# A change to a kernel

A Trainium2 kernel in raw Bass. Each change is traced through the code before it is run; then its result is given, and at the end why.

## The inputs

From the reference program:

~~~python
kernel_name = 'mk_gnn_resnorm_d4_gnn_r32_8bfa0f'
~~~

The reference program's inputs, by name, type and shape:

~~~text
x: float32 [3125, 64]
src: int32 [103125]
dst: int32 [103125]
edge_attr_32: float32 [103125, 32]
edge_weight: float32 [103125]
edge_weight1: float32 [103125, 1]
L0_gnn_W1: float32 [129, 64]
L0_gnn_b1: float32 [64]
L0_gnn_W2: float32 [64, 64]
L0_gnn_b2: float32 [64]
L1_gnn_We: float32 [32, 64]
L1_gnn_be: float32 [64]
L1_gnn_W1: float32 [64, 64]
L1_gnn_b1: float32 [64]
L1_gnn_W2: float32 [64, 64]
L1_gnn_b2: float32 [64]
L1_gnn_eps_gin: float32 []
L1_gnn_gamma: float32 [64]
L1_gnn_beta: float32 [64]
L2_gnn_layer_weights: float32 [4]
~~~

## The kernel

This version passes the check below. Parts that the changes do not touch are left out, as marked.

~~~python
from contextlib import ExitStack
import numpy as np
import concourse.bass as bass
from concourse import mybir
N, F, E, ED = 3125, 64, 103125, 32
P = 128
NB = -(-N // P)
NP = NB * P
SBE = 8 * P
NSB = -(-E // SBE)
EP = NSB * SBE
NT = EP // P
NCODE = NSB + 1
NROW = 16 * -(-NSB // 16)
EPL = NROW * SBE
WIN = 6
STEP = 5
PW = 3
PAIR = 16
LEAD = 4
CH = 512
NCH = N // CH
LASTW = 64
NCOL = NCH * CH + LASTW
NPAIR = NCOL // PAIR
NWIN = PW * NPAIR
TPW = 2
PT = PW * TPW
WE = TPW * P
WQ = NWIN // 6
RES = 9
# ... lines 32 to 38 stand in the diff
TURN_AT = 5
WTS, WTS1, WTSQ = 16 * 3, 16 * 3, 16 * 4
HALF = 96
EPS = 1e-5
ALPHA = 0.1
K2, K3 = 3, 10
KTOT = K2 + K3
CORDER = [0, NCH] + list(range(1, NCH))
NPOS = NCH + 1
NPIECE = NCH * NPC
TINY = float(np.finfo(np.float32).tiny)
C_ALL = 6
C_ACC = 7
V_DST, V_MIN, V_OVER, V_BASE, V_REL, V_CODE, V_WORST = 1, 2, 3, 6, 8, 14, 15
B_NEXT, B_MIN, B_DST, B_WORST, B_EW, B_HI = 1, 2, 3, 4, 5, 6
L_HOLDS, L_ROW0, L_LOW, L_ROWS = 3, 4, 19, 21
WARM = 12
PER, SLICES, PARTS = 5 * P, 5, 3
GT = 2
TILES = ((6, 7), (6, 7))
PER2 = len(TILES[0]) + len(TILES[1])
TABW = PARTS * NB * F // 2
# ... lines 61 to 71 left out
def build(nc, x, src, dst, eattr, ew, ew1, W1_0, b1_0, W2_0, b2_0, We, be, W1_1, b1_1, W2_1, b2_1,
          eps_gin, gamma, beta, lw, xt, src_cols, out):
    f32, i32, bf16 = mybir.dt.float32, mybir.dt.int32, mybir.dt.bfloat16
    ALU, ACT, AX = mybir.AluOpType, mybir.ActivationFunctionType, mybir.AxisListType.X
    ds = bass.ds
    ctx = ExitStack()
    with ctx:
        def sem(name):
            return ctx.enter_context(nc.semaphore(name))
        WORDS = 53200
        arena = ctx.enter_context(nc.sbuf_tensor("arena", [P, WORDS], f32))
        top = [0]
        def take(words):
            at = top[0]
            top[0] += words
            assert top[0] <= WORDS, (top[0], WORDS)
            return at
        def at(start, *shape, parts=P, part0=0):
            n = int(np.prod(shape))
            ap = arena[part0:part0 + parts, start:start + n]
            if len(shape) == 2:
                ap = ap.rearrange("p (a b) -> p a b", b=shape[1])
            if len(shape) == 3:
                ap = ap.rearrange("p (a b c) -> p a b c", b=shape[1], c=shape[2])
            return ap
        o_wres = take(RES * NCOL)
# ... lines 98 to 123 stand in the diff
        o_stage = take(2 * STR * QC)
# ... lines 125 to 131 stand in the diff
        o_rel = take(NSB * 8)
        o_ew = take(NSB * 8)
        o_wrec = take(2 * PT * 4)
        o_base = take(NSB)
        o_idx = take(2 * 8)
        o_lorow = take(NWIN)
        xa = at(o_xa, NB, F)
        aggT = at(o_agg, NP)
        stage = at(o_stage, 2, STR, QC)
        alo = at(o_alo, 2, PT, P)
        outer = at(o_outer, 2, PT, NB * WIN)
        X = at(o_tab, TABW).bitcast(bf16).rearrange("p (a s r f) -> p a s r f", a=SLICES, s=PARTS, f=F)
        SOH = at(o_tab + TABW, GT * SLICES * P // 2).bitcast(bf16).rearrange("p (z a e) -> p z a e", z=GT, e=P)
        codes = at(o_tab + TABW + GT * SLICES * P // 2, 2, GT, P)
# ... lines 146 to 152 stand in the diff
        EAT = at(o_oht, 2, 256)
        WEBD = at(o_qd, 256)
        rel = at(o_rel, NSB * 8)
        ewall = at(o_ew, NSB, 8)
        ewflat = at(o_ew, NSB * 8)
        wrec = at(o_wrec, 2, PT, 4)
        base_row = at(o_base, NSB, parts=1).bitcast(i32)
        idx = at(o_idx, 2, 8).bitcast(i32)
        lo_row = at(o_lorow, NWIN, parts=1).bitcast(i32)
        idxall = at(take(NCODE * 8), NCODE * 8).bitcast(i32)
        t = [o_wres]
        def tmp(words):
            a = t[0]
            t[0] += words
            assert t[0] <= o_iota
            return a
        dstN = at(tmp(SBE), SBE, parts=NROW).bitcast(i32)
        srcN = at(tmp(SBE), SBE, parts=NROW).bitcast(i32)
        ewN = at(tmp(SBE), SBE, parts=NROW)
        ew1N = at(tmp(SBE), SBE, parts=NSB)
        srcI = [at(tmp(SBE), SBE, parts=NROW).bitcast(i32) for _ in range(2)]
        rec = at(tmp(4 * SBE), SBE, 4, parts=NROW)
        dstF = at(tmp(SBE), SBE, parts=NROW)
        dstC = at(tmp(SBE), SBE, parts=NSB)
        bits = at(tmp(SBE), SBE, parts=NSB)
        over = at(tmp(6), 6, parts=NSB)
        bminD = at(tmp(NSB), NSB, parts=NSB)
        bB = at(tmp(NSB), NSB)
        starts = at(tmp(NWIN), NWIN, parts=NSB)
        above = at(tmp(NWIN), NWIN, parts=NSB)
        holds = at(tmp(NWIN), NWIN, parts=NSB)
        edges = at(tmp(2), 2, parts=NSB)
        below = at(tmp(CH), CH, parts=WQ)
        lohi = at(tmp(30), 30, parts=WQ)
# ... lines 187 to 190 left out
        srcT = at(tmp(GT * P), GT, P, parts=NCODE)
        hiT = at(tmp(GT * P), GT, P, parts=NCODE)
        codeT = at(tmp(GT * P), GT, P, parts=NCODE)
        iotaW = at(o_stage, NP)
        genB = [at(o_alo, NCOL), at(o_g, NCOL)]
        genA = [at(o_g + NCOL + P * b, P) for b in range(2)]
        genrec = at(o_tab, NT, 4)
        assert NCOL <= o_tab - o_alo and NCOL + 2 * P <= o_ew - o_g
# ... lines 199 to 212 left out
        o_l1 = o_g
        w1n = at(o_l1, F, parts=F)
        w2n = at(o_l1 + F, HALF, parts=F + 1)
        b1n = at(o_l1 + F + HALF, 1, parts=F)
# ... lines 217 to 221 left out
        x2 = at(take(NB * F), NB, F)
        assert o_lo == o_xa
        o_ring = take(RING * PIECE * CH)
        ring = at(o_ring, RING, PIECE * CH)
        xs = [at(take(NB * F), NB, F) for _ in range(2)]
        comb = at(take(NB * F), NB, F)
        gb = at(take(NB * F), NB, F)
        accS = at(take(3 * CH), 3, CH)
        accL = at(take(P), P)
        post = at(take(4 * F), 4, F)
        nsc = at(take(12 * NB), 12, NB)
        lwt = at(take(16), 16)
        deg_str = at(take((NCH + 1) * STR), NCH + 1, STR)
        banks = [ctx.enter_context(nc.psum_tensor(f"bank{i}", [P, CH], f32)) for i in range(8)]
        psW = [banks[0][:, 0:NB * PAIR], banks[1][:, 0:NB * PAIR]]
        psPre = banks[2]
        psT = banks[4]
        psSeg = banks[5]
        iotaP = banks[7][:, P:2 * P]
        wcols = banks[7][:, 0:PW * WIN]
        dsel = banks[7][:, 32:32 + PT * WIN].rearrange("p (a b) -> p a b", b=WIN)
# ... lines 243 to 255 left out
        s.consts = sem("consts")
# ... lines 257 to 316 left out
        s.flag = sem("flag")
# ... lines 318 to 325 left out
        def layer_signals(layer):
# ... lines 327 to 333 left out
            r.seg = two(f"seg{layer}")
            r.agg = two(f"agg{layer}")
# ... lines 336 to 355 left out
        R = [layer_signals(0), layer_signals(1)]
# ... lines 357 to 359 left out
        def edge_loop(eng, layer, superblock, quarter_end=None, after=None):
            r = R[layer]
            lead = 0 if layer else LEAD
            for i in range(lead):
                superblock(r, i, i // 2, i % 2, None, None, None, None, None, True)
                if after:
                    after(i)
            with eng.Fori(0, NLOOP // 16) as u:
                for q in range(2):
                    with eng.Fori(0, 4) as m:
                        for b in range(2):
                            h = 8 * u + 4 * q + m + lead // 2
                            kh = 8 * u + 4 * q + m + layer * (NLOOP // 2)
                            superblock(r, 2 * h + b, h, b, 2 * kh + b, kh, q, 2 * m + b, u + layer * (NLOOP // 16), True)
                    if quarter_end:
                        quarter_end(2 * u + q + layer * (NLOOP // 8), q, u + layer * (NLOOP // 16))
            for i in range(lead + NLOOP, NSB):
                k = i + NLOOP
                if layer == 0 or k >= NPAIR:
                    k = None
                superblock(r, i, i // 2, i % 2, k, None if k is None else k // 2, None, i - NLOOP, None, i + 1 < NSB)
            if layer == 1 and quarter_end:
                quarter_end(NQ, None, None)
        def by_order(eng, general, ordered):
            is_bad = eng.value_load(flag, min_val=0, max_val=1)
            with eng.If(is_bad > 0):
                general()
            with eng.Else():
                ordered()
# ... lines 389 to 397 left out
        def fetched(h, b):
            return PER2 * h + b * len(TILES[0])
        def following(h, b):
            return (h, 1) if b == 0 else (h + 1, 0)
        def exists(r, i):
            return not isinstance(i, int) or i < (NCODE if r is R[0] else NSB)
# ... lines 404 to 410 left out
        def _(sp):
# ... lines 412 to 421 left out
            sp.wait_ge(s.flag, 1)
# ... lines 423 to 426 left out
            def superblock(r, i, h, b, k, kh, q, mb, qh, more):
                if exists(r, i + 1):
                    load_code(r, i + 1, 1 - b)
                if r is R[0]:
# ... lines 431 to 433 left out
                    for half in range(2):
                        sp.dma_start(QD[(SPAN + 1) * half:(SPAN + 1) * half + SPAN, b, F * half:F * half + F],
                                     d_q[ds(base, SPAN), :]).then_inc(r.qd[b], 16)
# ... lines 437 to 439 left out
                if k is not None:
                    sp.wait_ge(s.low_v, L_ROWS)
                    sp.wait_ge(s.st_rec, 16)
                    for w in range(PW):
                        lo = sp.value_load(lo_row[0:1, ds(PW * k + w, 1)], min_val=0, max_val=EP - WE)
# ... lines 445 to 452 left out
            def ordered0():
                sp.dma_start(codes[:, 0, :, :].rearrange("p z e -> p (z e)"), d_code[0:1, :].to_broadcast([P, GT * P])).then_inc(R[0].code[0], 16)
                edge_loop(sp, 0, superblock)
# ... lines 456 to 458 left out
            def general(r):
                with sp.Fori(0, NSB) as i:
                    sp.wait_ge(r.m_agg, (NCH + 1) * i + 1)
                    sp.dma_start(idx[:, 0, :], rows(src, i)).then_inc(r.m_ld, 16)
                    sp.dma_start(idx[:, 1, :], rows(dst, i)).then_inc(r.m_ld, 16)
                    if r is R[1]:
                        sp.dma_start(EAT[:, 0, :], eattr[:, ds(256 * i, 256)]).then_inc(r.m_ld, 16)
                sp.wait_ge(r.m_agg, (NCH + 1) * NSB + 1)
            def general0():
# ... lines 468 to 477 left out
                general(R[0])
            by_order(sp, general0, ordered0)
# ... lines 480 to 483 left out
            def ordered1():
                sp.dma_start(codes[:, 0, :, :].rearrange("p z e -> p (z e)"), d_code[0:1, :].to_broadcast([P, GT * P])).then_inc(R[1].code[0], 16)
                edge_loop(sp, 1, superblock)
            by_order(sp, lambda: general(R[1]), ordered1)
# ... lines 488 to 526 left out
                    sp.dma_start(out[(NB - 1) * P:N, :], x2[0:N - (NB - 1) * P, NB - 1, :]).then_inc(s.st_out, 16)
            sp.wait_ge(s.st_out, 16 * NPOS)
        @block.gpsimd
        def _(pool):
            g = nc.gpsimd
            g.memset(ident, 0.0).then_inc(s.ident, 1)
            pool.wait_ge(s.ident, 1)
            g.affine_select(out=ident, in_=ident, compare_op=ALU.not_equal, fill=1.0, base=0,
                            pattern=[[-1, P]], channel_multiplier=1).then_inc(s.ident, 1)
            g.memset(ones, 1.0).then_inc(s.ident, 1)
            pool.wait_ge(s.ident, 3)
            g.memset(xT[F:F + 1, :], 1.0).then_inc(s.clear, 1)
            pool.wait_ge(s.clear, 2)
            g.iota(iota, pattern=[[1, P]], base=0, channel_multiplier=0, allow_small_or_imprecise_dtypes=True).then_inc(s.consts, 1)
            pool.wait_ge(s.ld_dst, 16)
            g.tensor_scalar(dstC, dstN[0:NSB, :], float(N - 1), None, ALU.min).then_inc(s.dst_c, 1)
            g.memset(at(o_qd, 2, P), 0.0).then_inc(s.clear, 1)
            g.iota(first, pattern=[[PAIR, 2], [STEP, PW]], base=0, channel_multiplier=2 * PAIR, allow_small_or_imprecise_dtypes=True).then_inc(s.consts, 1)
            g.iota(starts, pattern=[[PAIR, NPAIR], [STEP, PW]], base=0, channel_multiplier=0, allow_small_or_imprecise_dtypes=True).then_inc(s.consts, 1)
            g.iota(qtab0, pattern=[[P, SLICES]], base=0, channel_multiplier=1, allow_small_or_imprecise_dtypes=True).then_inc(s.consts, 1)
            g.iota(wcols0, pattern=[[STEP, PW], [1, WIN]], base=-PAIR, channel_multiplier=0, allow_small_or_imprecise_dtypes=True).then_inc(s.consts, 1)
            g.memset(aggT, 0.0).then_inc(s.consts, 1)
# ... lines 549 to 555 stand in the diff
                                         bass.IndirectOffsetOnAxis(ap=idx[:, b, j:j + 1], axis=0)).then_inc(r.g[b], 16)
            pool.wait_ge(s.flag, 1)
            def general(r):
                with pool.Fori(0, NSB) as i:
                    pool.wait_ge(r.m_ld, 16 * (2 if r is R[0] else 3) * (i + 1))
                    pool.wait_ge(r.m_dst, i + 1)
                    pool.nop(nofuse=True)
                    for j in range(8):
                        g.indirect_dma_start(G[:, 0, j, 0:F], None, d_p if r is R[0] else d_t1,
                                             bass.IndirectOffsetOnAxis(ap=idx[:, 0, j:j + 1], axis=0)).then_inc(r.m_g, 16)
                    if r is R[0]:
                        for j in range(8):
                            g.indirect_dma_start(G[:, 1, j, 0:F], None, d_q,
                                                 bass.IndirectOffsetOnAxis(ap=idx[:, 1, j:j + 1], axis=0)).then_inc(r.m_g, 16)
            def general0():
                pool.wait_ge(s.st_q, 32)
                g.iota(iotaW, pattern=[[1, NP]], base=0, channel_multiplier=0, allow_small_or_imprecise_dtypes=True).then_inc(s.gen_iota, 1)
                general(R[0])
# ... lines 574 to 580 stand in the diff
            d = nc.vector
            start_rings(v, [s.pair_v, [s.pair_step]] + [x for r in R for x in (r.agg, r.add, [r.m_agg, r.soh])])
            V_IN = [0]
            def prep(ins):
                V_IN[0] += 1
                ins.then_inc(s.prep_v, 1)
                v.wait_ge(s.prep_v, V_IN[0])
            d.memset(w1ab[F:F + 1, :], 0.0).then_inc(s.clear1, 1)
            d.memset(w2p, 0.0).then_inc(s.clear, 1)
            v.wait_ge(s.ld_dst, 16)
            prep(d.tensor_copy(dstF, dstN))
            assert V_IN[0] == V_DST
            v.wait_ge(s.ident, 3)
            line = dstF[0:NSB, :]
            prep(d.tensor_scalar(bminD, ident[0:NSB, 0:NSB], line[:, 0:1], None, ALU.mult))
            assert V_IN[0] == V_MIN
            nxt = banks[4][0:NSB, 128:128 + WE]
            last = SBE - WE
            def unsorted(to, later, shift, earlier, bits_):
                v.wait_ge(s.bad, to)
                d.scalar_tensor_tensor(bits_, later, float(-shift), earlier, ALU.add, ALU.is_lt,
                                       accum_out=over[:, to:to + 1]).then_inc(s.bad, 1)
# ... lines 603 to 605 left out
            unsorted(1, line[:, WE:SBE], WIN, dstC[:, 0:last], bits[:, 0:last])
            v.wait_ge(s.bc_t, B_NEXT)
            unsorted(2, nxt, WIN, dstC[:, last:SBE], bits[:, 0:WE])
            d.scalar_tensor_tensor(over[:, 3:4], nxt[:, 0:1], 0.0, dstC[:, SBE - 1:SBE], ALU.add, ALU.is_lt).then_inc(s.bad, 1)
            d.scalar_tensor_tensor(over[:, 4:5], line[:, 0:1], float(SPAN - 1), dstC[:, SBE - 1:SBE], ALU.add, ALU.is_lt).then_inc(s.bad, 1)
            v.wait_ge(s.bad, 5)
            prep(d.tensor_reduce(over[:, 5:6], over[:, 0:5], AX, ALU.max))
            assert V_IN[0] == V_OVER
            prep(d.tensor_copy(edges[:, 1:2], nxt[:, 0:1]))
            v.wait_ge(s.bc_t, B_MIN)
            prep(d.tensor_copy(base_row, banks[5][0:1, 0:NSB]))
            prep(d.tensor_copy(bB, banks[5][:, 0:NSB]))
            assert V_IN[0] == V_BASE
            v.wait_ge(s.bc_t, B_DST)
            for half in range(2):
                prep(d.tensor_tensor(rel.rearrange("p (i k) -> p k i", k=8)[:, 4 * half:4 * half + 4, :],
# ... lines 622 to 625 left out
            prep(d.tensor_copy(srcT, srcN[0:NCODE, :].rearrange("p (q k) -> p k q", k=8)[:, 8 - GT:8, :]))
            prep(d.tensor_scalar(hiT, srcT, float(PER), None, ALU.is_ge))
            for part in range(2, SLICES):
                prep(d.scalar_tensor_tensor(hiT, srcT, float(PER * part), hiT, ALU.is_ge, ALU.add))
            prep(d.scalar_tensor_tensor(codeT, hiT, float(-PER), srcT, ALU.mult, ALU.add))
            assert V_IN[0] == V_CODE
            v.wait_ge(s.bc_t, B_WORST)
            prep(d.tensor_reduce(worst, banks[7][0:1, 0:NSB], AX, ALU.max))
            assert V_IN[0] == V_WORST
            d.tensor_scalar(flag, worst, 0.0, None, ALU.is_gt).then_inc(s.flag, 1)
            v.wait_ge(s.flag, 1)
# ... lines 637 to 665 left out
                    low(d.scalar_tensor_tensor(lohi[:, 18:24], lohi[:, 0:6], float(SBE), lohi[:, 18:24], ALU.mult, ALU.add))
                    low(d.tensor_scalar(lohi[:, 24:30], lohi[:, 18:24], float(-SBE), float(EP - WE), ALU.add, ALU.min))
                    assert V_LOW[0] == L_LOW
                    v.wait_ge(s.low_t, 14)
                    for half in range(2):
                        low(d.tensor_copy(lo_row.rearrange("p (a q) -> p q a", q=6)[:, 3 * half:3 * half + 3, :],
                                          banks[half][0:1, 0:3 * WQ].rearrange("p (q a) -> p q a", a=WQ)))
                    assert V_LOW[0] == L_ROWS
            def halves(x_):
                return x_.rearrange("p (r a) f -> p r a f", a=SLICES)
            def part(z):
                return X[:, :, z, :, :].rearrange("p a r f -> p r a f")
            def rests(layer, whole, rest):
                v.wait_ge(s.tab, 5 * layer + 1)
                d.tensor_tensor(halves(rest), halves(whole), part(0), ALU.subtract).then_inc(s.tab, 1)
                v.wait_ge(s.tab, 5 * layer + 3)
                d.tensor_tensor(halves(rest), halves(rest), part(1), ALU.subtract).then_inc(s.tab, 1)
            rests(0, PQ[:, :, 0:F], rest0)
            v.wait_ge(s.consts, C_ALL)
            def one_hots(r, i, h, b):
                v.wait_ge(r.seg[b], h + 1)
# ... lines 687 to 693 stand in the diff
                n = len(TILES[b])
# ... lines 695 to 700 stand in the diff
                                           ALU.is_equal, ALU.mult).then_inc(r.sel, 1)
                for z, tile in enumerate(TILES[b]):
                    v.wait_ge(r.sel, 2 * fetched(h, b) + z + 1)
                    d.tensor_reduce(G[:, b, tile, 0:F], psY[z].rearrange("p r f -> p f r"), AX, ALU.add).then_inc(r.sel, 1)
            def pair_low(k, kh, b):
                v.wait_ge(s.wrec[b], 16 * PW * (kh + 1))
                v.wait_ge(s.pair_t[b], kh + 1)
                w_ = wrec[:, b]
                bc = lambda f, n: w_[:, :, f:f + 1].to_broadcast([P, PT, n])
                hp, bp = following(kh, b)
                v.wait_ge(s.pair_v[bp], hp + 1)
                v.wait_ge(s.pair_step, 5 * k + 1)
                d.tensor_scalar(wcols, wcols, float(PAIR), None, ALU.add).then_inc(s.pair_step, 1)
                d.tensor_tensor(alo[:, b], bc(0, P), iotaP.unsqueeze(1).to_broadcast([P, PT, P]), ALU.is_equal).then_inc(s.pair_step, 1)
                d.tensor_tensor(hi1, bc(1, NB), iotaP[:, 0:NB].unsqueeze(1).to_broadcast([P, PT, NB]), ALU.is_equal).then_inc(s.pair_step, 1)
            def pair_outer(k, kh, b):
                w_ = wrec[:, b]
                bc = lambda f, n: w_[:, :, f:f + 1].to_broadcast([P, PT, n])
                v.wait_ge(s.pair_step, 5 * k + 1 + 1)
                d.tensor_tensor(dsel.rearrange("p (w t) j -> p w t j", w=PW),
                                w_[:, :, 2:3].rearrange("p (w t) o -> p w t o", w=PW).to_broadcast([P, PW, TPW, WIN]),
                                wcols.rearrange("p (w j) -> p w j", w=PW).unsqueeze(2).to_broadcast([P, PW, TPW, WIN]),
                                ALU.is_equal).then_inc(s.pair_step, 1)
                v.wait_ge(s.pair_step, 5 * k + 4 + 1)
                d.tensor_tensor(dsel, dsel, bc(3, WIN), ALU.mult).then_inc(s.pair_step, 1)
                v.wait_ge(s.pair_step, 5 * k + 5 + 1)
                d.tensor_tensor(outer[:, b].rearrange("p t (c j) -> p t c j", j=WIN),
                                hi1.unsqueeze(3).to_broadcast([P, PT, NB, WIN]),
                                dsel.unsqueeze(2).to_broadcast([P, PT, NB, WIN]), ALU.mult).then_inc(s.pair_v[b], 1)
            def superblock(r, i, h, b, k, kh, q, mb, qh, more):
                base = v.value_load(base_row[0:1, ds(i, 1)], min_val=0, max_val=N - 1)
                if k is not None:
                    pair_low(k, kh, b)
# ... lines 734 to 741 stand in the diff
                if k is not None:
                    pair_outer(k, kh, b)
                if more:
                    select(r, i + 1, hn, bn)
                v.wait_ge(r.seg[b], h + 1 + 1)
                v.wait_ge(r.agg[bn], hn + 1)
                cols = aggT[0:F + 1, ds(base, SPAN)]
                d.tensor_tensor(cols, psSeg[0:F + 1, 64 * b:64 * b + SPAN], cols, ALU.add).then_inc(r.agg[b], 1)
                if exists(r, i + 2):
                    source_one_hot(r, h + 1, b)
            def ordered0():
# ... lines 753 to 759 stand in the diff
                source_one_hot(R[0], 0, 0)
                select(R[0], 0, 0, 0)
                source_one_hot(R[0], 0, 1)
                edge_loop(v, 0, superblock, None, after)
            def gen_block(n, resident):
                steps = 2 * NT + 1
                v.wait_ge(s.gen_step, steps * n + 1)
                d.tensor_scalar(gen_n, gen_n, 1.0, None, ALU.add).then_inc(s.gen_step, 1)
                with v.Fori(0, NT // 2) as h:
                    for b in range(2):
                        v.wait_ge(s.gen_mm[b], NT // 2 * n + h + 1)
                        d.tensor_tensor(genB[b], iotaW[:, 0:NCOL], genrec[:, ds(2 * h + b, 1), 2].to_broadcast([P, NCOL]),
                                        ALU.is_equal).then_inc(s.gen_op[b], 1)
                        v.wait_ge(s.gen_step, steps * n + 4 * h + (2 * b + 2))
                        d.tensor_copy(gen_cur[b], genrec[:, ds(2 * h + b, 1), :].rearrange("p o f -> p (o f)")).then_inc(s.gen_step, 1)
                        v.wait_ge(s.gen_step, steps * n + 4 * h + (2 * b + 3))
                        d.scalar_tensor_tensor(gen_wn[b], gen_cur[b][:, 1:2], gen_n, gen_cur[b][:, 3:4], ALU.is_equal, ALU.mult).then_inc(s.gen_step, 1)
                        v.wait_ge(s.gen_step, steps * n + 4 * h + (2 * b + 4))
                        d.tensor_scalar(genA[b], iota, gen_cur[b][:, 0:1], gen_wn[b], ALU.is_equal, ALU.mult).then_inc(s.gen_op[b], 1)
            def general(r):
                steps = 5 if r is R[0] else 3
                with v.Fori(0, NSB) as i:
                    v.wait_ge(r.m_ld, 16 * (2 if r is R[0] else 3) * (i + 1))
                    v.wait_ge(r.m_agg, (NCH + 1) * i + 1)
                    d.tensor_copy(dcol, idx[:, 1, :]).then_inc(r.m_step, 1)
                    d.tensor_copy(wcol, ewflat[:, ds(8 * i, 8)]).then_inc(r.m_step, 1)
                    d.tensor_scalar(idx[:, 1, :], idx[:, 1, :], NP - 1, None, ALU.min).then_inc(r.m_dst, 1)
                    v.wait_ge(r.m_g, P * (2 if r is R[0] else 1) * (i + 1))
                    g0, g1 = G[:, 0, :, 0:F], G[:, 1, :, 0:F]
                    if r is R[0]:
                        d.tensor_tensor(g0, g0, g1, ALU.add).then_inc(r.m_step, 1)
                        v.wait_ge(r.m_step, steps * i + 3)
                        d.tensor_tensor(g1, w1c.unsqueeze(1).to_broadcast([P, 8, F]), wcol.unsqueeze(2).to_broadcast([P, 8, F]), ALU.mult).then_inc(r.m_step, 1)
                        v.wait_ge(r.m_step, steps * i + 4)
                        d.tensor_tensor(g0, g0, g1, ALU.add).then_inc(r.m_step, 1)
                    else:
                        v.wait_ge(r.m_pre, i + 1)
                        d.tensor_tensor(g0, psPre.rearrange("p (k f) -> p k f", f=F), g0, ALU.add).then_inc(r.m_step, 1)
                    v.wait_ge(r.m_step, steps * i + steps)
                    d.tensor_scalar(g0, g0, 0.0, None, ALU.max).then_inc(r.m_msg, 1)
                    def chunk(c, w_):
                        for k in range(8):
                            v.wait_ge(r.m_mm[k % 2], 4 * (NCH + 1) * i + 4 * c + (k // 2 + 1))
                            d.tensor_tensor(genOH[k % 2][:, 0:w_], iotaW[:, ds(CH * c, w_)], dcol[:, k:k + 1].to_broadcast([P, w_]),
                                            ALU.is_equal).then_inc(r.m_oh[k % 2], 1)
                        for b in range(2):
                            v.wait_ge(r.m_mm[b], 4 * (NCH + 1) * i + 4 * c + 5)
                        v.wait_ge(r.m_agg, (NCH + 1) * i + c + 1)
                        d.tensor_tensor(aggT[:, ds(CH * c, w_)], psSeg[:, 0:w_], aggT[:, ds(CH * c, w_)], ALU.add).then_inc(r.m_agg, 1)
                    chunks(v, chunk)
                v.wait_ge(r.m_agg, (NCH + 1) * NSB + 1)
            def general0():
# ... lines 812 to 823 left out
                general(R[0])
            v.wait_ge(s.ew_c, 2)
            by_order(v, general0, ordered0)
# ... lines 827 to 857 left out
            def ordered1():
                one_hots(R[1], 0, 0, 0)
                source_one_hot(R[1], 0, 0)
                select(R[1], 0, 0, 0)
                source_one_hot(R[1], 0, 1)
                edge_loop(v, 1, superblock)
            by_order(v, lambda: general(R[1]), ordered1)
# ... lines 865 to 937 left out
            def post_chunks(k, old, new, steps):
                for t_, c in enumerate(CORDER):
# ... lines 940 to 945 left out
                    if t_ or not isinstance(k, int) or k:
                        v.wait_ge(s.comb_v if steps is step2 else s.xs_v, NPOS * k + t_)
                    if steps is step2:
# ... lines 949 to 1026 left out
        def _(act):
# ... lines 1028 to 1030 left out
            act.dma_start(w1ab[0:F, 0:F], W1_0[0:F, :]).then_inc(s.ld_wts1, 16)
            act.dma_start(w1ab[0:F, F:P], W1_0[F:2 * F, :]).then_inc(s.ld_wts1, 16)
            act.wait_ge(s.clear1, 1)
            act.dma_start(w1ab[F:F + 1, F:P], b1_0.rearrange("(o f) -> o f", o=1)).then_inc(s.ld_wts1, 16)
            act.wait_ge(s.clear, 3)
            for b in range(2):
                for half in range(2):
                    row = (SPAN + 1) * half + SPAN
# ... lines 1039 to 1041 left out
            for q in range(2):
                act.dma_start(first2[0:1, q:q + 1], lw[0:1].rearrange("(o k) -> o k", o=1)).then_inc(s.stg[q], 16)
# ... lines 1044 to 1057 left out
                a.activation(ewall.rearrange("p i k -> p k i")[:, 4 * half:4 * half + 4, :],
                             banks[2 + half][:, 0:4 * NSB].rearrange("p (k i) -> p k i", i=NSB), ACT.Copy).then_inc(s.ew_c, 1)
            act.wait_ge(s.bc_t, B_HI)
            a.activation(hiS, banks[5][:, 0:GT * NSB].rearrange("p (z i) -> p z i", z=GT), ACT.Copy).then_inc(s.hi_c, 1)
            def casts(layer, rest):
                act.wait_ge(s.tab, 5 * layer + 2)
                cast(1, rest)
                if layer == 0:
                    store_q(16, NB)
                act.wait_ge(s.tab, 5 * layer + 4)
                cast(2, rest)
            casts(0, rest0)
            act.wait_ge(s.prep_v, V_DST)
            a.activation(rec[:, :, 2], dstF, ACT.Copy).then_inc(s.rec_c, 1)
            act.wait_ge(s.ld_ew, 16)
            a.activation(rec[:, :, 3], ewN, ACT.Copy).then_inc(s.rec_c, 1)
            act.dma_start(xa, x.rearrange("(a p) f -> p a f", p=P)).then_inc(s.ld_x, 16)
            act.dma_start(beB, be.rearrange("(o f) -> o f", o=1).to_broadcast([P, F])).then_inc(s.ld_wts, 16)
            def product_copy(r, h, b):
                act.wait_ge(r.tr[b], h + 1 + 1)
                act.wait_ge(r.pre[b], h + 1)
                a.activation(OHT[:, b, :], psT[0:2 * (SPAN + 1), :], ACT.Copy).then_inc(r.trc[b], 1)
# ... lines 1080 to 1090 stand in the diff
                if k is not None:
                    act.wait_ge(s.pair_t[b], kh + 1 + 1)
                    prod = psW[b].rearrange("p (c j) -> p c j", j=PAIR)
                    if q is not None:
                        act.wait_ge(s.stg[q], 16 * qh + 16)
                        a.activation(Wres[:, :, ds(PAIR * k, PAIR)], prod[:, 0:RES, :], ACT.Copy).then_inc(s.pair_e[b], 1)
                        a.activation(stage[:, q, :, ds(PAIR * mb, PAIR)], prod[:, RES:NB, :], ACT.Copy).then_inc(s.pair_e[b], 1)
                    else:
                        a.activation(Wres[:, :, PAIR * k:PAIR * k + PAIR], prod[:, 0:RES, :], ACT.Copy).then_inc(s.pair_e[b], 1)
                        a.activation(W6[:, :, PAIR * mb:PAIR * mb + PAIR], prod[:, RES:NB, :], ACT.Copy).then_inc(s.pair_e[b], 1)
            def quarter_end(Q, q, qh):
                if q is None:
                    return
                act.wait_ge(s.pair_e[0], 8 * Q + 8 + 1)
                act.wait_ge(s.pair_e[1], 8 * Q + 8 + 1)
                act.dma_start(d_w[:, ds(Q, 1), :, :].rearrange("p o a e -> p o (a e)"),
                              stage[:, q:q + 1, :, :].rearrange("p o a e -> p o (a e)")).then_inc(s.stg[q], 16)
            def norm(v_sem, v_at, y, tmp_, sc, a_sem):
                act.wait_ge(v_sem, v_at)
                a.activation(tmp_, y, ACT.Square).then_inc(a_sem, 1)
                act.wait_ge(v_sem, v_at + 2)
                a.activation(sc[:, 4, :], sc[:, 3, :], ACT.Sqrt).then_inc(a_sem, 1)
# ... lines 1113 to 1117 left out
            def ordered(layer):
                act.wait_ge(s.ld_idx, 16)
                for b in range(2):
                    indices(R[layer], b, b)
                if layer == 0:
                    product_copy(R[layer], 0, 0)
                edge_loop(act, layer, superblock, quarter_end, None if layer else after)
# ... lines 1125 to 1145 left out
            act.wait_ge(s.flag, 1)
            by_order(act, general0, lambda: ordered(0))
# ... lines 1148 to 1152 left out
            by_order(act, lambda: act.nop(nofuse=True), lambda: ordered(1))
# ... lines 1154 to 1212 left out
        def _(pe):
            t = nc.tensor
            start_rings(pe, [s.pair_t, s.gen_mm] + [x for r in R for x in ((r.pre, r.tr, r.seg, r.m_mm) if r is R[0] else (r.pre, r.seg, r.m_mm))])
# ... lines 1216 to 1222 left out
            def by_edge(bank, rows_, sem_):
                for k in range(8):
                    last = t.transpose(banks[bank + k // 4][:, NSB * (k % 4):NSB * (k % 4) + NSB],
                                       rows_.rearrange("p (q k) -> p k q", k=8)[:, k, :], ident[0:NSB, 0:NSB])
# ... lines 1227 to 1231 left out
            for g4 in range(7):
                if g4 >= 2:
                    pe.wait_ge(s.pq_c, g4 - 1)
                for n in range(4 * g4, min(4 * g4 + 4, NB)):
                    last = t.matmul(banks[2 + g4 % 2][:, P * (n % 4):P * (n % 4) + P], xT[0:F + 1, P * n:P * n + P],
                                    w1ab[0:F + 1, :], start=True, stop=True)
# ... lines 1238 to 1248 left out
            def transposes(r, h, b):
                hp, bp = (h, 1) if b == 0 else (h + 1, 0)
                pe.wait_ge(r.oh[b], 2 * h + 2)
                for j in range(4):
                    last = t.transpose(psT[0:2 * (SPAN + 1), P * j:P * j + P],
                                       OH[:, b, 2 * j:2 * j + 2, :].rearrange("p k c -> p (k c)"), ident)
                last.then_inc(r.tr[b], 1)
            def products(r, h, b):
                pe.wait_ge(r.add[b], h + 1)
                if r is R[0]:
                    pe.wait_ge(r.trc[b], h + 1)
                    pe.wait_ge(r.qd[b], 32 * (h + 1))
                    for j in range(4):
                        last = t.matmul(psPre[:, P * j:P * j + P], OHT[:, b, P * j:P * j + P], QD[:, b, :], start=True, stop=True)
                else:
                    pe.wait_ge(r.ea[b], 16 * (h + 1))
                    for j in range(2):
                        last = t.matmul(psPre[:, 2 * P * j:2 * P * j + 2 * P], EAT[:, b, P * j:P * j + P], WEBD, start=True, stop=True)
                last.then_inc(r.pre[b], 1)
            def gather(r, i, b):
                pe.wait_ge(r.soh, i + 1 + 1)
                for g in range(len(TILES[b])):
                    for a_ in range(SLICES):
                        for z in range(PARTS):
                            last = t.matmul(psY[g], SOH[:, g, a_, :], X[:, a_, z, :, :], start=a_ == z == 0, stop=a_ == SLICES - 1 and z == PARTS - 1)
                    last.then_inc(r.y, 1)
            def superblock(r, i, h, b, k, kh, q, mb, qh, more):
                hn, bn = following(h, b)
                if more and r is R[0]:
                    pe.wait_ge(r.trc[b], h + 1)
                    transposes(r, hn, bn)
                pe.wait_ge(r.relu[b], h + 1)
# ... lines 1281 to 1287 stand in the diff
                    products(r, hn, bn)
                if k is not None:
                    pe.wait_ge(s.pair_v[b], kh + 1 + 1)
                    pe.wait_ge(s.pair_e[b], 2 * kh + 1)
                    prod = psW[b].rearrange("p (c j) -> p c j", j=PAIR)
                    for w in range(PW):
                        for j in range(TPW):
                            last = t.matmul(prod[:, :, STEP * w:STEP * w + WIN], alo[:, b, TPW * w + j, :],
                                            outer[:, b, TPW * w + j, :].rearrange("p (c j) -> p c j", j=WIN), start=j == 0, stop=j == TPW - 1)
                    last.then_inc(s.pair_t[b], 1)
                if exists(r, i + 2):
                    gather(r, i + 2, b)
            def after(i):
                each = lambda x_, q: x_.rearrange("p (a q) -> p q a", q=6)[:, q, :]
                if i == 0:
                    pe.wait_ge(s.low_v, L_HOLDS)
                    for q in range(6):
                        last = t.matmul(banks[0][0:WQ, q:q + 1], each(above, q), ones[0:NSB, :], start=True, stop=True)
                    last.then_inc(s.low_t, 1)
                if i == 1:
                    for q in range(6):
                        for half in range(2):
# ... lines 1310 to 1317 left out
            def ordered(layer):
# ... lines 1319 to 1324 left out
                edge_loop(pe, layer, superblock, None, None if layer else after)
                pe.wait_ge(R[layer].agg[0], NSB // 2 + 1 + 1)
                pe.wait_ge(R[layer].agg[1], NSB // 2 + 1)
# ... lines 1328 to 1343 left out
            def general(r):
                with pe.Fori(0, NSB) as i:
                    if r is R[1]:
                        pe.wait_ge(r.m_ld, 48 * (i + 1))
                        for j in range(2):
                            last = t.matmul(psPre[:, 2 * P * j:2 * P * j + 2 * P], EAT[:, 0, P * j:P * j + P], WEBD, start=True, stop=True)
                        last.then_inc(r.m_pre, 1)
                    pe.wait_ge(r.m_msg, i + 1)
                    pe.nop(nofuse=True)
                    def chunk(c, w_):
                        pe.wait_ge(r.m_agg, (NCH + 1) * i + c + 1)
                        for k in range(8):
                            pe.wait_ge(r.m_oh[k % 2], 4 * (NCH + 1) * i + 4 * c + (k // 2 + 1))
                            beside = ones if r is R[0] else wcol[:, k:k + 1]
                            t.matmul(psSeg[0:F, 0:w_], G[:, 0, k, 0:F], genOH[k % 2][:, 0:w_], start=k == 0, stop=k == 7)
                            t.matmul(psSeg[F:P, 0:w_], beside.to_broadcast([P, F]), genOH[k % 2][:, 0:w_],
                                     start=k == 0, stop=k == 7).then_inc(r.m_mm[k % 2], 1)
                    chunks(pe, chunk)
                pe.wait_ge(r.m_agg, (NCH + 1) * NSB + 1)
            def general0():
# ... lines 1364 to 1369 left out
                general(R[0])
            pe.wait_ge(s.flag, 1)
            by_order(pe, general0, lambda: ordered(0))
# ... lines 1373 to 1380 left out
            by_order(pe, lambda: general(R[1]), lambda: ordered(1))
# ... lines 1382 to 1488 left out
~~~

## The check

Each version is built for the chip and then run in the instruction-level simulator with its race detector on. The run must end, and the outputs must be finite and agree with the reference within bounds. A version can fail by a data race, a semaphore race, a deadlock, NaN or inf, wrong values, a read of memory that it has not written, or a refusal by the build. The simulator fills memory that was never written with NaN and refuses most reads of bytes that still belong to an earlier tile.

## Change 1, to the kernel above

~~~diff
--- before.py
+++ after.py
@@ -32,7 +32,7 @@
 STR = NB - RES
 QC = 128
 SPAN = 47
-FG = 80
+FM = F + 1
 PIECE = 4
 NPC = STR // PIECE
 RING = 6
@@ -98,26 +98,24 @@
         o_w6 = take(STR * LASTW)
         o_iota = take(P)
         o_ident = take(P)
-        o_w1ab = take(P)
         o_w2 = take(HALF)
         o_be = take(F)
         o_hi1 = take(PT * NB)
-        o_small = take(111)
+        o_small = take(32)
         o_lo = top[0]
         Wres = at(o_wres, RES, NCOL)
         W6 = at(o_w6, STR, LASTW)
         iota = at(o_iota, P)
         ident = at(o_ident, P)
-        w1ab = at(o_w1ab, P)
         w2p = at(o_w2, HALF)
         beB = at(o_be, F)
         hi1 = at(o_hi1, PT, NB)
         ones = at(o_small, 1)
         first = at(o_small + 1, 6, parts=WQ)
-        wcols0 = at(o_small + 25, PW * WIN)
-        first2 = at(o_small + 105, 2)
-        flag = at(o_small + 107, 1, parts=1).bitcast(i32)
-        worst = at(o_small + 108, 1, parts=1)
+        wcols0 = at(o_small + 7, PW * WIN)
+        first2 = at(o_small + 25, 2)
+        flag = at(o_small + 27, 1, parts=1).bitcast(i32)
+        worst = at(o_small + 28, 1, parts=1)
         onesM = ones.to_broadcast([P, P])
         o_xa = take(NB * F)
         o_agg = take(NP)
@@ -125,7 +123,8 @@
         o_alo = take(2 * PT * P)
         o_outer = take(2 * PT * NB * WIN)
         o_tab = take(3760)
-        o_g = take(2 * 8 * FG)
+        o_g = take(2 * 8 * F)
+        o_m = take(2 * 8 * FM)
         o_oh = take(2 * 8 * (SPAN + 1))
         o_oht = take(2 * 4 * P)
         o_qd = take(2 * P)
@@ -146,7 +145,9 @@
         hiS = at(o_tab + TABW + GT * (SLICES * P // 2 + 2 * P), GT, NSB)
         qtab0 = at(o_tab + TABW + GT * (SLICES * P // 2 + 2 * P + NSB), SLICES)
         assert TABW + GT * (SLICES * P // 2 + 2 * P + NSB) + SLICES <= 3760 and NB * P == SLICES * PER
-        G = at(o_g, 2, 8, FG)
+        G = at(o_g, 2, 8, F)
+        M = at(o_m, 2, 8, FM)
+        w1ab = at(o_g, P)
         OH = at(o_oh, 2, 8, SPAN + 1)
         OHT = at(o_oht, 2, 4 * P, parts=2 * (SPAN + 1))
         QD = at(o_qd, 2, P, parts=2 * (SPAN + 1))
@@ -549,7 +550,7 @@
             def superblock(r, i, h, b, k, kh, q, mb, qh, more):
                 table = d_p if r is R[0] else d_t1
                 pool.wait_ge(r.idx[b], h + 1)
-                pool.wait_ge(r.seg[b], h + 1)
+                pool.wait_ge(r.add[b], h + 1)
                 pool.nop(nofuse=True)
                 for j in range(TILES[b][0]):
                     g.indirect_dma_start(G[:, b, j, 0:F], None, table,
@@ -574,7 +575,12 @@
             pool.wait_ge(s.st_p, 32)
             by_order(pool, general0, lambda: edge_loop(pool, 0, superblock))
             pool.wait_ge(s.st_t1, 16)
-            by_order(pool, lambda: general(R[1]), lambda: edge_loop(pool, 1, superblock))
+            def ordered1():
+                edge_loop(pool, 1, superblock)
+                for b in range(2):
+                    pool.wait_ge(R[1].g[b], 16 * TILES[b][0] * (NSB // 2 + 1 - b))
+                    pool.wait_ge(R[1].agg[b], NSB // 2 + 1 - b + 1)
+            by_order(pool, lambda: general(R[1]), ordered1)
             g.memset(accL, 0.0).then_inc(s.consts, 1)
         @block.vector
         def _(v):
@@ -687,7 +693,7 @@
                 d.tensor_tensor(OH[:, b, :, 0:SPAN],
                                 rel[:, ds(8 * i, 8)].unsqueeze(2).to_broadcast([P, 8, SPAN]),
                                 iotaP[:, 0:SPAN].unsqueeze(1).to_broadcast([P, 8, SPAN]), ALU.is_equal).then_inc(r.oh[b], 1)
-                beside = OH[:, b][:, :, SPAN:SPAN + 1] if r is R[0] else G[:, b, :, F:F + 1]
+                beside = OH[:, b][:, :, SPAN:SPAN + 1] if r is R[0] else M[:, b, :, F:F + 1]
                 d.tensor_copy(beside, ewflat[:, ds(8 * i, 8)].unsqueeze(2)).then_inc(r.oh[b], 1)
             def source_one_hot(r, h, b):
                 v.wait_ge(r.code[b], 16 * (h + 1))
@@ -695,6 +701,7 @@
                 d.tensor_tensor(SOH[:, 0:n], codes[:, b, GT - n:GT].unsqueeze(2).to_broadcast([P, n, SLICES, P]),
                                 qtab.unsqueeze(1).unsqueeze(3).to_broadcast([P, n, SLICES, P]), ALU.is_equal).then_inc(r.soh, 1)
             def select(r, i, h, b):
+                v.wait_ge(r.add[b], h + 1)
                 for z, tile in enumerate(TILES[b]):
                     v.wait_ge(r.y, fetched(h, b) + z + 1)
                     d.scalar_tensor_tensor(psY[z], iota[:, 0:SLICES].unsqueeze(2).to_broadcast([P, SLICES, F]), hiS[:, tile - 8 + GT, ds(i, 1)], psY[z],
@@ -734,8 +741,8 @@
                 v.wait_ge(r.sel, 2 * fetched(h, b) + 2 * len(TILES[b]))
                 v.wait_ge(r.pre[b], h + 1 + 1)
                 v.wait_ge(r.g[b], 16 * TILES[b][0] * (h + 1))
-                rows_ = G[:, b, :, 0:F]
-                d.tensor_tensor(rows_, psPre.rearrange("p (k f) -> p k f", f=F), rows_, ALU.add).then_inc(r.add[b], 1)
+                v.wait_ge(r.seg[b], h + 1)
+                d.tensor_tensor(M[:, b, :, 0:F], psPre.rearrange("p (k f) -> p k f", f=F), G[:, b], ALU.add).then_inc(r.add[b], 1)
                 hn, bn = following(h, b)
                 if more:
                     one_hots(r, i + 1, hn, bn)
@@ -753,7 +760,7 @@
                 prep(d.tensor_copy(wcols, wcols0))
                 prep(d.tensor_copy(iotaP, iota))
                 for b in range(2):
-                    prep(d.memset(G[:, b, :, F:F + 1], 1.0))
+                    prep(d.memset(M[:, b, :, F:F + 1], 1.0))
                 prep(d.tensor_copy(qtab, qtab0))
                 v.wait_ge(s.hi_c, 1)
                 one_hots(R[0], 0, 0, 0)
@@ -1080,11 +1087,12 @@
             def indices(r, i, b):
                 a.activation(idx[:, b, :], idxall[:, ds(8 * i, 8)], ACT.Copy).then_inc(r.idx[b], 1)
             def superblock(r, i, h, b, k, kh, q, mb, qh, more):
+                if exists(r, i + 2):
+                    act.wait_ge(r.g[b], 16 * TILES[b][0] * (h + 1))
+                    indices(r, i + 2, b)
                 act.wait_ge(r.add[b], h + 1 + 1)
-                rows_ = G[:, b, :, 0:F]
+                rows_ = M[:, b, :, 0:F]
                 a.activation(rows_, rows_, ACT.Relu).then_inc(r.relu[b], 1)
-                if exists(r, i + 2):
-                    indices(r, i + 2, b)
                 hn, bn = following(h, b)
                 if more and r is R[0]:
                     product_copy(r, hn, bn)
@@ -1281,7 +1289,7 @@
                 pe.wait_ge(r.oh[b], 2 * h + 2)
                 pe.wait_ge(r.agg[b], h + 1)
                 for j in range(8):
-                    last = t.matmul(psSeg[0:F + 1, 64 * b:64 * b + SPAN], G[:, b, j, 0:F + 1], OH[:, b, j, 0:SPAN],
+                    last = t.matmul(psSeg[0:F + 1, 64 * b:64 * b + SPAN], M[:, b, j, :], OH[:, b, j, 0:SPAN],
                                     start=j == 0, stop=j == 7)
                 last.then_inc(r.seg[b], 1)
                 if more:
~~~

### Trace

**Step 1. Hunks in order.**
- `FG = 80` goes and `FM = F + 1` (65) comes.
- `o_w1ab` goes, `o_small` shrinks from 111 to 32, and `wcols0`, `first2`, `flag`, `worst` move inside it.
- `o_g` becomes 2·8·64 words, and `o_m` (2·8·65) is added after it.
- `G` is [2,8,64], `M` is [2,8,65], and `w1ab` now lies at `o_g`.
- Pool gathers wait on `r.add[b]` instead of `r.seg[b]`.
- Pool's layer 1 gains waits on `R[1].g` and `R[1].agg` before `g.memset(accL, 0.0)`.
- `one_hots` writes the extra column into `M`, and `select` waits on `r.add[b]`.
- The vector add waits on `r.seg[b]` and writes `M` from `psPre` and `G`. The ones memset goes to `M`.
- ACT refreshes `idx` before its relu, after waiting on `r.g[b]`, and relu works on `M`.
- The segment matmul reads `M`.

**Step 2. Space.** NB = 25, STR = 16, NSB = 101, NCOL = 3136, NPAIR = 196, PT = 6.
- Up to `o_lo`: 28224 + 1024 + 128 + 128 + 96 + 64 + 150 + 32 = 29846.
- Then xa 1600, agg 3200, stage 4096, alo 1536, outer 1800, tab 3760 give 45838.
- g 1024 gives 46862, m 1040 gives 47902, oh 768, oht 1024 and qd 256 give 49950.
- rel 808, ew 808, wrec 48, base 101, idx 16, lorow 588 and idxall 816 give 53135.

The limit is 53200, so 65 words (260 bytes per partition) remain: 212,540 of 212,800 bytes. The later set from `o_lo` is 1600 + 12288 + 3200 + 1600 + 1600 + 1536 + 128 + 256 + 300 + 16 + 112 = 22636, ending at 52482 as far as printed. The asserts still hold: 3136 ≤ 3336 and 3392 ≤ 4920. Nothing printed refuses the build.

**Step 3. The small block.** `ones` 0, `first` 1–6, `wcols0` 7–24 (18 words), `first2` 25–26, `flag` 27, `worst` 28. None overlap and all are under 32. Hidden definitions might use `o_small`, but no printed one does.

**Step 4. `w1ab` inside `G`.** It covers words 0–127 of `G`, that is `G[:, 0, 0:2, :]`. Could a gather overwrite it before the PE reads it? The readers are the setup matmuls `t.matmul(banks[2 + g4 % 2]..., w1ab[0:F + 1, :])`. Pool's layer 0 starts only after `pool.wait_ge(s.st_p, 32)`, the store of the product those matmuls make. `select` touches tiles 6 and 7, words 384–511, outside `w1ab`. Whether hidden lines 199 to 212 place a setup buffer at `o_g` cannot be read. The printed overlays there include `genB[1]`, `xs[1]` and `o_l1`; the first belongs to the general path. `w1n` and its neighbours already shared `G`'s space, so they cannot stay live through layer 0.

**Step 5. `G` ring.** `start_rings(v, ...)` puts 1 in `r.add`. Does the gather for i = 0 pass? `add[0] >= 1` holds. For i = 2 (h = 1, b = 0) it needs 2, which is add 0 complete, and that add is the last reader of `G[:, 0]`. For i = 100 (h = 50) it needs 51, add 98. `select` for tiles 6 and 7 uses the same value for its own buffer. In the vector queue add(i−1) precedes select(i+1), so that wait can always be met. `G` is protected in both directions, since the add waits for `r.g[b]` ≥ 96(h+1) and for `r.sel`.

**Step 6. `M` ring.** Writer: the add after `v.wait_ge(r.seg[b], h + 1)`. For i = 0 the initial 1 suffices. For i = 2 it needs 2, the segment matmul of superblock 0, the last reader of `M[:, 0]`. Relu waits on `add[b]` ≥ h+2, and PE waits on `relu[b]`. Column F: layer 0 memsets it for both buffers with `prep`, which waits, ahead of every add. Layer 1 writes it in `one_hots` after `seg[b]` ≥ h+1 and PE waits on `oh[b]` ≥ 2h+2. All 65 columns are therefore written before the matmul. For layer 1's first write, the vector queue has already waited on the last layer 0 segment values. This ring is sound.

**Step 7. `idx` ring and deadlock.** ACT writes `idx` for 0 and 1 before the loop. At superblock i it waits `g[b]` ≥ 96(h+1), then writes for i+2. Pool gathers i+2 after `idx[b]` ≥ h+2 and add i. Is there a cycle? g(i) needs idx(i), written at ACT step i−2, and add(i−2), which needs g(i−2), sel, pre and seg(i−4). Relu(i) needs add(i), which needs g(i) anyway. PE's products(i+1) follows relu(i). Every dependency points to earlier work. At the layer 0 tail, i = 99 writes row 101, inside the 102 rows; i = 100 writes none. Layer 1 stops at row 100. ACT's layer 0 wait for add(100) covers the last gather before layer 1 rewrites `idx`. Counts on `g[b]` cannot mix, because the i+2 gathers start only after `idx` and add(i).

**Step 8. `psPre`.** products(i+1) overwrites the bank that add(i) reads. PE reaches it after `relu[b]` ≥ h+1, and relu follows add(i). The index base on relu is in the rings; the order of the chain is unchanged. The add has one PSUM input (`psPre`), one SBUF input and an SBUF output, which is legal.

**Step 9. `accL`.** Its place is 29846 + 21824 = 51670 to 51798. Before, it fell within `idxall`; now it covers the end of `base_row` (51614–51715), all of `idx` (51715–51731) and the start of `lo_row` (51731 on). Who still reads these?
- Gathers read `idx`: `g[0]` ≥ 96·51 and `g[1]` ≥ 96·50 are the exact totals of 101 superblocks.
- Vector reads `base_row` at each superblock: `agg[0]` ≥ 52 and `agg[1]` ≥ 51 are 1 plus all trips.
- SP reads `lo_row` up to k = 195 (superblock 99). Those reads precede the `wrec` DMAs that `pair_low` waits for, ahead of agg 99.
- ACT's `idx` writes precede the gathers.

All are closed in the ordered path. In the general path `general(R[1])` has no such wait after its last gathers, so `memset(accL)` could meet `idx`; that branch runs only if `flag` is set, and dst order decides that.

**Step 10. Other late buffers.** `post`, `nsc`, `lwt`, `deg_str` now fall on `lo_row` and `idxall` (52319 on); `lwt` at 52354 formerly sat just past `idxall`. Their writers are in hidden lines, so a load of `lwt` before layer 1 ends cannot be excluded, nor is one shown. `ring`, `x2` and most of `xs` keep their relation to the buffers up to `o_g`.

**Step 11. Weighing.** No printed line gives a fault on the ordered path. The riskiest new access is `g.memset(accL, 0.0)` over `idx`, `base_row` and `lo_row`, closed by `pool.wait_ge(R[1].agg[b], NSB // 2 + 1 - b + 1)` and the `g` wait. A race from hidden late loads or the general branch remains the main alternative. The forecast is a pass.

Verdict before the run: it passes the check (chance of passing: 77 in 100).

### Result

The version passed the check. It also gave the right result on a Trainium2 chip.

## Why change 1 passed

A near version failed with a data race:

~~~text
RaceCondition: Single-core race (core 0)
WRITE(arena) without proper synchronization with prior op READ(arena) which is DVE_sequencer instruction #8096, but this WRITE is only synchronized with DVE_sequencer instructions through #8081.
Prior Instruction I-4191 : DVE TensorLoad out=[R[DVE_tmp_load_arena_4190]] in=[dt.int32@arena_set+51713:[[53200, 1], [1, 1]]] 
Current Instruction I-2122 :  PL Memset out=[dt.float32@arena_set+51670:[[53200, 128], [1, 128]]] mode=Const constant=0  update:S[consts]++1
~~~

From that version to this one:

~~~diff
--- before.py
+++ after.py
@@ -580,4 +580,5 @@
                 for b in range(2):
                     pool.wait_ge(R[1].g[b], 16 * TILES[b][0] * (NSB // 2 + 1 - b))
+                    pool.wait_ge(R[1].agg[b], NSB // 2 + 1 - b + 1)
             by_order(pool, lambda: general(R[1]), ordered1)
             g.memset(accL, 0.0).then_inc(s.consts, 1)
~~~

The easiest place to break is `g.memset(accL, 0.0)` at the end of Pool's stream. The change shrinks `o_small`, drops `o_w1ab` and resizes the gather buffers. `accL` therefore moves from inside `idxall` (words 51877–52004) to 51670–51797, over the tail of `base_row` (51614–51714), all of `idx` and part of `lo_row`. The message confirms 51670.

In the near version Pool waited only on `R[1].g`. The last gather waits on `r.add[0]`, which proves superblock 98's add and nothing later in the vector queue. Word 51713 is `base_row[99]`, read by `v.value_load(base_row[0:1, ds(i, 1)]` in superblock 99. That is the unordered pair the message names: the read at #8096, while Pool was ordered only through #8081.

The added `pool.wait_ge(R[1].agg[b], NSB // 2 + 1 - b + 1)` asks for 52 and 51: the initial 1 plus 51 even and 50 odd superblocks. Each `agg` increment follows its superblock's load in the vector queue, so all reads are done.

In the starting kernel `accL` lay over `idxall`, whose last ACT read feeds the last gather through `r.idx[b]`. The rule, that a write must be synchronized with another engine's earlier read of the same words, is from the message. The general branch appears not run.

The trace in hindsight. The forecast was right. Step 9 decided it: it placed `accL` at 51670, found `base_row`, `idx` and `lo_row` under it, and closed the vector reads with `agg` 52 and 51. Step 5's initial 1 in `r.add` rests on `start_rings`, whose body is left out; step 8's remark that relu's index base is in the rings has no printed support, since neither printed `start_rings` list names `r.relu`, and `pe.wait_ge(r.relu[b], h + 1)` holds the PE for relu(i) only if that count starts at 0; steps 4 and 10 left doubts on hidden overlays and late loads. The pass settles those for the path the simulator took. Step 9's doubt about `general(R[1])` and `idx` stays open, since the near run's `base_row` load shows the ordered path; the passing version still adds no wait there.

To carry over. When a change resizes arena buffers, recompute which old buffers each overlaid late buffer covers, and check that the writer waits for the last reader of each one, not only for its own engine's last inputs.
